# A change to a kernel

A Trainium2 kernel in raw Bass. Each change is traced through the code before it is run; then its result is given, and at the end why.

## The inputs

From the reference program:

~~~python
kernel_name = 'mk_macaron_d2_jaxref_r4_4fc705'
~~~

The reference program's inputs, by name, type and shape:

~~~text
L0_attn_x: float32 [4, 1024, 256]
L0_attn_Wqkv: float32 [768, 256]
L0_attn_bqkv: float32 [768]
L0_attn_Wpre: float32 [16, 16]
L0_attn_Wpost: float32 [16, 16]
L0_attn_Wout: float32 [256, 256]
L0_attn_bout: float32 [256]
L0_ffn_Wr: float32 [256, 8]
L0_ffn_br: float32 [8]
L0_ffn_W_up: float32 [4, 256, 682]
L0_ffn_b_up: float32 [4, 682]
L0_ffn_W_down: float32 [8, 682, 256]
L0_ffn_b_down: float32 [8, 256]
L1_attn_w_qkv: float32 [256, 768]
L1_attn_proj_matrix: float32 [16, 16, 64]
L1_attn_w_out: float32 [256, 256]
L1_attn_b_out: float32 [256]
L1_ffn_W_r: float32 [256, 256]
L1_ffn_W_k: float32 [256, 256]
L1_ffn_W_v: float32 [256, 256]
L1_ffn_mu_r: float32 [256]
L1_ffn_mu_k: float32 [256]
~~~

## The kernel

This version passes the check below. Parts that the changes do not touch are left out, as marked.

~~~python
import math
from contextlib import ExitStack, contextmanager
import concourse.bass as bass
from concourse import mybir
P = 128
ALU = mybir.AluOpType
ACT = mybir.ActivationFunctionType
F32 = mybir.dt.float32
BF16 = mybir.dt.bfloat16
I32 = mybir.dt.int32
AX_X = mybir.AxisListType.X
BATCH, SEQ, DIM = 4, 1024, 256
KC = DIM // P
TILES = BATCH * SEQ // P
# ... lines 15 to 20 left out
def chain(engine, sem):
    count = [0]
    def link(instruction):
        count[0] += 1
        instruction.then_inc(sem, 1)
        engine.wait_ge(sem, count[0])
    return link
@contextmanager
def stage_semaphores(nc, name):
    taken = []
    def sem(n):
        taken.append(nc.alloc_semaphore(name=f"{name}_{n}"))
        return taken[-1]
# ... lines 34 to 36 left out
def layernorm_stats(nc, g, name, x_in=None, copies=()):
    with ExitStack() as ctx:
        sem = ctx.enter_context(stage_semaphores(nc, name))
        x_in_done = [sem(f"x_in{b}") for b in range(BATCH)]
# ... lines 41 to 45 left out
        block = ctx.enter_context(nc.Block())
        per = TILES // BATCH
        @block.sync
        def _(sp):
            if x_in is not None:
                for b in range(BATCH):
                    sp.dma_start(g.x[:, b * per:(b + 1) * per, :],
                                 x_in[b * SEQ:(b + 1) * SEQ, :].rearrange("(t p) d -> p t d", p=P)).then_inc(x_in_done[b], 16)
            for to, source in copies:
                sp.dma_start(to, source).then_inc(copied, 16)
            if copies:
                sp.wait_ge(copied, 16 * len(copies))
        @block.vector
        def _(dve):
            nc.vector.memset(g.minus_half[:, :], -0.5).then_inc(half_set, 1)
            for t in range(TILES):
                if x_in is not None and t % per == 0:
                    dve.wait_ge(x_in_done[t // per], 16)
                nc.vector.bn_stats(g.stats[:, t, :], g.x[:, t, :]).then_inc(stats_ready, 1)
            dve.wait_ge(stats_ready, TILES)
            for t in range(TILES):
                nc.vector.bn_aggr(g.aggr[:, t, :], g.stats[:, t, :]).then_inc(aggr_ready, 1)
            dve.wait_ge(aggr_ready, TILES)
            nc.vector.tensor_scalar(g.var_eps[:, :], g.aggr[:, :, 1], LN_EPS, None, ALU.add).then_inc(variance_ready, 1)
        @block.gpsimd
        def _(pool):
            pool.wait_ge(half_set, 1)
            pool.wait_ge(variance_ready, 1)
            nc.gpsimd.tensor_tensor(g.rstd[:, :], g.var_eps[:, :], g.minus_half[:, :], ALU.pow)
# ... lines 75 to 77 left out
        sb = lambda n, s, d=F32: ctx.enter_context(nc.sbuf_tensor(n, s, d))
# ... lines 79 to 85 left out
def store(nc, g, out):
    with ExitStack() as ctx:
        sem = ctx.enter_context(stage_semaphores(nc, "out"))
        stored = sem("x_stored")
        block = ctx.enter_context(nc.Block())
        @block.sync
        def _(sp):
            per = TILES // BATCH
            for b in range(BATCH):
                sp.dma_start(out[b * SEQ:(b + 1) * SEQ, :].rearrange("(t p) d -> p t d", p=P),
                             g.x[:, b * per:(b + 1) * per, :]).then_inc(stored, 16)
            sp.wait_ge(stored, 16 * BATCH)
def channel_mix(nc, g, name, w_r, w_k, w_v, mu_r, mu_k, x_in=None):
    layernorm_stats(nc, g, f"{name}_ln", x_in)
    with ExitStack() as ctx:
        sb = lambda n, s, d=F32: ctx.enter_context(nc.sbuf_tensor(f"{name}_{n}", s, d))
        ps = lambda n, s: ctx.enter_context(nc.psum_tensor(f"{name}_{n}", s, F32))
        sem = ctx.enter_context(stage_semaphores(nc, name))
# ... lines 104 to 133 left out
        block = ctx.enter_context(nc.Block())
# ... lines 135 to 142 left out
        def _(sp):
            for n, wt in enumerate((w_r, w_k, w_v)):
                sp.dma_start(w[:, n], wt.rearrange("(c p) d -> p c d", p=P)).then_inc(weights_in, 16)
            for n, m in enumerate((mu_r, mu_k)):
                sp.dma_start(mu[:, n, :], m).then_inc(weights_in, 16)
        @block.vector
        def _(dve):
# ... lines 150 to 176 left out
            dve.sem_inc(delta_ready, 1)
# ... lines 178 to 186 left out
        def _(pool):
            def difference(n, slot):
                pool.wait_ge(xT_ready, n + 2)
                pool.wait_ge(mixed_ready, n + 1)
                nc.gpsimd.tensor_tensor(diff[:, :, :], xT[:, slot, :, 1:CHUNK + 1], xT[:, slot, :, 0:CHUNK], ALU.subtract).then_inc(diff_ready, 1)
            def step(n, slot, left):
                pool.wait_ge(krelu_ready, n + 1)
                pool.wait_ge(delta_ready, n + 1)
                nc.gpsimd.tensor_tensor(kact[:, :, :], krelu[:, :, :], krelu[:, :, :], ALU.mult).then_inc(kact_ready, 1)
                if left >= 1:
                    difference(n + 1, 1 - slot)
                pool.wait_ge(delta_ready, n + 2)
                xs = g.x[:, bass.ds(n * CT, CT), :]
                nc.gpsimd.tensor_tensor(xs, xs, delta[:, slot], ALU.add).then_inc(added, 1)
            pool.sem_inc(added, 2)
            pool.sem_inc(mixed_ready, 1)
            pool.sem_inc(kact_ready, 1)
            pool.wait_ge(edge_zero, 1)
            difference(0, 0)
            chunks(pool, step)
        @block.scalar
        def _(act):
            def copy_transposed(n, slot):
                act.wait_ge(transposed, n + 1)
                act.wait_ge(mixed_ready, n + 1)
                if slot == 0:
                    nc.scalar.copy(xT[:, 1, :, 0:1], psT[:, :, CHUNK - 1:CHUNK])
                nc.scalar.copy(xT[:, slot, :, 1:CHUNK + 1], psT[:, :, :]).then_inc(xT_ready, 1)
            def step(n, slot, left):
                if left >= 1:
                    copy_transposed(n + 1, 1 - slot)
                act.wait_ge(r_done, n + 1)
                act.wait_ge(delta_ready, n + 1)
                nc.scalar.activation(gate[:, :, :], psR[:, :, :], ACT.Sigmoid).then_inc(gate_ready, 1)
            act.sem_inc(xT_ready, 1)
            act.sem_inc(gate_ready, 1)
            copy_transposed(0, 0)
            chunks(act, step)
        @block.tensor
        def _(pe):
# ... lines 227 to 256 left out
HD = DIM // HEADS
# ... lines 258 to 270 left out
def talking_heads(nc, g, x_dram, w_qkv, b_qkv, w_pre, w_post, w_post_all, w_out, b_out, cos, sin, same_token):
    with ExitStack() as ctx:
        sb = lambda n, s, d=F32: ctx.enter_context(nc.sbuf_tensor(f"at_{n}", s, d))
        ps = lambda n, s: ctx.enter_context(nc.psum_tensor(f"at_{n}", s, F32))
        sem = ctx.enter_context(stage_semaphores(nc, "at"))
# ... lines 276 to 327 left out
        const_in = sem("const_in")
        const_ready = sem("const_ready")
# ... lines 330 to 332 left out
        x_in = sem("x_in")
# ... lines 334 to 373 left out
        block = ctx.enter_context(nc.Block())
# ... lines 375 to 396 left out
        def _(sp):
            bc = lambda a: a.partition_broadcast(P)
            for dst, src in ((wqkv[:, :, :], w_qkv.rearrange("(c p) d -> p c d", p=P)),
                             (wout[:, :, :], w_out),
                             (bqkv[:, :], bc(b_qkv)), (bout[:, :], bc(b_out)),
                             (cost[:, :, :], cos.rearrange("(t p) f -> p t f", p=P)),
                             (sint[:, :, :], sin.rearrange("(t p) f -> p t f", p=P)),
                             (wpre[:, 0, :], w_pre[0:P, :]), (wpre[:, 1, :], w_pre[P:DIM, :]),
                             (wpost16[:, :], w_post), (samet[:, :], same_token),
                             (wabs[:, :], bc(w_post_all))):
                sp.dma_start(dst, src).then_inc(const_in, 16)
            for b in range(BATCH):
                rows = x_dram[bass.ds(b * SEQ, SEQ), :].rearrange("(t p) d -> p t d", p=P)
                sp.dma_start(x[:, :, :], rows).then_inc(x_in, 16)
                sp.wait_ge(x_ready, (b + 1) * BT)
                sp.dma_start(rows, x[:, :, :]).then_inc(x_out, 16)
                sp.wait_ge(x_out, (b + 1) * 16)
        @block.vector
        def _(dve):
            for sem_ in (q_hi_done, max_done, bias_done, rsum_done, wp_part, wp_ready):
                dve.sem_inc(sem_, SLOTS)
            dve.sem_inc(a_lo_done, 2)
            dve.sem_inc(rot_read, 1)
            nc.vector.memset(minus_half[:, :], -0.5).then_inc(const_ready, 1)
            dve.wait_ge(const_in, 16 * CONSTS)
            nc.vector.tensor_scalar(wpre[:, :, :], wpre[:, :, :], SCALE, None, ALU.mult).then_inc(const_ready, 1)
            nc.vector.tensor_tensor(wpost[:, :, :], wpost16[:, :].unsqueeze(2).broadcast_to([P, HEADS, GI]),
                                    samet[:, :].rearrange("p (g i) -> p g i", i=GI), ALU.mult).then_inc(const_ready, 1)
            nc.vector.memset(ones[:, :], 1.0).then_inc(const_ready, 1)
            nc.vector.memset(vmax[:, 3:4], 0.5).then_inc(const_ready, 1)
            nc.vector.tensor_reduce(wmax[:, :], wabs[:, :], AX_X, ALU.max, apply_absolute_value=True).then_inc(const_ready, 1)
            nc.vector.tensor_tensor(wsquare[:, :, :], wqkv[:, :, 2 * DIM:], wqkv[:, :, 2 * DIM:], ALU.mult).then_inc(const_ready, 1)
            nc.vector.tensor_reduce(vmax[:, 1:2], bqkv[:, 2 * DIM:], AX_X, ALU.max, apply_absolute_value=True).then_inc(const_ready, 1)
            dve.wait_ge(const_ready, 8)
            nc.vector.tensor_scalar(unscale[:, :], wmax[:, :], HEADS / A_MAX, 1e-30, ALU.mult, ALU.max).then_inc(const_ready, 1)
            dve.wait_ge(const_ready, 9)
            nc.vector.reciprocal(rescale[:, :], unscale[:, :]).then_inc(const_ready, 1)
            dve.wait_ge(const_ready, 10)
            nc.vector.tensor_scalar(wpost[:, :, :], wpost[:, :, :], rescale[:, 0:1], P_SCALE, ALU.mult, ALU.mult).then_inc(const_ready, 1)
# ... lines 436 to 438 left out
            nc.vector.tensor_scalar(vmax[:, 2:3], vmax[:, 2:3], DIM ** 0.5, vmax[:, 1:2], ALU.mult, ALU.add).then_inc(norm_ready, 1)
# ... lines 440 to 453 left out
            def row_max(n, slot):
# ... lines 455 to 457 left out
                nc.vector.tensor_scalar(nbias[:, slot:slot + 1], nmax[:, slot:slot + 1], math.log(P_SCALE), None, ALU.add).then_inc(bias_done, 1)
# ... lines 459 to 486 left out
            with dve.Fori(0, BATCH) as b:
                dve.wait_ge(x_in, (b + 1) * 16)
# ... lines 489 to 491 left out
                dve.sem_inc(stats_waited, 1)
# ... lines 493 to 495 left out
                nc.vector.tensor_scalar(var_eps[:, :], aggr[:, :, 1], LN_EPS, None, ALU.add).then_inc(var_ready, 1)
# ... lines 497 to 506 left out
                for t in range(BT):
# ... lines 508 to 511 left out
                    nc.vector.tensor_tensor(qkv[:, :], psL[:, t % 2, 0:3 * DIM], bqkv[:, :], ALU.add).then_inc(qkv_ready, 1)
# ... lines 513 to 523 left out
                    nc.vector.tensor_tensor(rot[:, :, 1, :], rot[:, :, 1, :], rope_a[:, :, 1, :], ALU.add).then_inc(rot_ready, 1)
                    dve.wait_ge(rot_ready, (m + 1) * 2)
                    dve.sem_inc(rot_read, 1)
# ... lines 527 to 535 left out
                for t in range(BT):
                    m = b * BT + t
                    nc.vector.tensor_tensor(x[:, t, :], x[:, t, :], bout[:, :], ALU.add).then_inc(biased, 1)
                    dve.wait_ge(biased, m + 1)
                    dve.wait_ge(out_done, m + 1)
                    nc.vector.tensor_tensor(x[:, t, :], x[:, t, :], psL[:, t % 2, 0:DIM], ALU.add).then_inc(x_ready, 1)
        @block.gpsimd
        def _(pool):
            for sem_ in (q_built, p_lo_done):
                pool.sem_inc(sem_, SLOTS)
            pool.sem_inc(v_ready, 1)
            pool.wait_ge(const_ready, 11)
# ... lines 548 to 566 left out
            with pool.Fori(0, BATCH) as b:
                pool.wait_ge(var_ready, b + 1)
                nc.gpsimd.tensor_tensor(rstd[:, :], var_eps[:, :], minus_half[:, :], ALU.pow).then_inc(rstd_ready, 1)
                for t in range(BT):
# ... lines 571 to 573 left out
                    pool.sem_inc(v_waited, 1)
# ... lines 575 to 582 left out
        def _(act):
            for sem_ in (exp_done, p_hi_done):
                act.sem_inc(sem_, SLOTS)
            act.sem_inc(a_hi_done, 2)
            act.sem_inc(oT_ready, 1)
# ... lines 588 to 637 left out
        def _(pe):
            pe.sem_inc(logits_done, SLOTS)
            pe.sem_inc(mixed_done, 2 * SLOTS)
            pe.sem_inc(rot_transposed, 1)
            pe.wait_ge(const_ready, 8)
# ... lines 643 to 732 left out
FEAT = 64
# ... lines 734 to 738 left out
def linear_attention(nc, g, name, w_qkv, proj, w_out, b_out):
    layernorm_stats(nc, g, f"{name}_ln")
    with ExitStack() as ctx:
        sb = lambda n, s, d=F32: ctx.enter_context(nc.sbuf_tensor(f"{name}_{n}", s, d))
        ps = lambda n, s: ctx.enter_context(nc.psum_tensor(f"{name}_{n}", s, F32))
        sem = ctx.enter_context(stage_semaphores(nc, name))
# ... lines 745 to 769 left out
        const_in = sem("const_in")
# ... lines 771 to 796 left out
        block = ctx.enter_context(nc.Block())
# ... lines 798 to 805 left out
        def _(sp):
            sp.dma_start(wqkv[:, :, :], w_qkv.rearrange("(c p) d -> p c d", p=P)).then_inc(const_in, 16)
            sp.dma_start(wout[:, :, :], w_out.rearrange("(c p) d -> p c d", p=P)).then_inc(const_in, 16)
            sp.dma_start(bout[:, :], b_out.partition_broadcast(P)).then_inc(const_in, 16)
            sp.wait_ge(diag_zero, 1)
            for h in range(HEADS):
                c, m = h // HPC, h % HPC
                sp.dma_start(proj_diag[m * HD:(m + 1) * HD, c, m * FEAT:(m + 1) * FEAT], proj[h]).then_inc(diag_in, 16)
        on_act = lambda u: u % 2 == 0
        @block.vector
        def _(dve):
# ... lines 817 to 822 left out
            def feature(b, u):
# ... lines 824 to 829 left out
                nc.vector.scalar_tensor_tensor(into, psF[:, u % FS, :], 0.0, exped[:, u % FS, :], ALU.max, ALU.add).then_inc(psF_free, 1)
            def normalise(b, o):
# ... lines 832 to 840 left out
                dve.sem_inc(psF_free, 2)
            def add_bias(b, t):
# ... lines 843 to 846 left out
                nc.vector.tensor_tensor(delta[:, t % 2], psQ[:, s, 0:DIM], bout[:, :], ALU.add).then_inc(delta_ready, 1)
                dve.wait_ge(delta_ready, n + 1)
                dve.sem_inc(slot_free[s], 1)
            dve.sem_inc(psF_free, FS)
# ... lines 851 to 854 left out
            dve.wait_ge(const_in, 16 * 3)
# ... lines 856 to 874 left out
        def _(pool):
            pool.sem_inc(delta_free, 2)
            with pool.Fori(0, BATCH) as b:
                for t in range(BT):
                    n = b * BT + t
                    pool.wait_ge(delta_ready, n + 1)
                    xs = g.x[:, bass.ds(n, 1), :].rearrange("p a d -> p (a d)")
                    nc.gpsimd.tensor_tensor(xs, xs, delta[:, t % 2], ALU.add).then_inc(delta_free, 1)
        @block.scalar
        def _(act):
            act.sem_inc(psT_free, 1)
            act.sem_inc(slot_free[0], 1)
            act.sem_inc(slot_free[1], 1)
            act.sem_inc(exp_ready, FS)
            act.wait_ge(ones_set, 3)
            def copy_kvT(b, half):
# ... lines 891 to 893 left out
                act.sem_inc(slot_free[half], 1)
            with act.Fori(0, BATCH) as b:
                for h in range(HB):
# ... lines 897 to 899 left out
                    act.sem_inc(psT_free, 1)
                    for k in range(6):
# ... lines 902 to 912 left out
                        act.sem_inc(slot_free[u % 2], 1)
# ... lines 914 to 928 left out
                for m in range(2):
                    rows, cols = slice(m * FEAT, (m + 1) * FEAT), slice(m * HD, (m + 1) * HD)
                    for k in range(2):
# ... lines 932 to 935 left out
                        nc.scalar.copy(pick(k_sum), source[:, :, :, lo + HD:lo + V1].broadcast_to([FEAT, 2, 2, HD])).then_inc(kv_ready, 1)
                act.wait_ge(kv_ready, b * 8 + 8)
                act.sem_inc(psT_free, 1)
# ... lines 939 to 943 left out
        def _(pe):
# ... lines 945 to 956 left out
            pe.wait_ge(const_in, 16 * 3)
# ... lines 958 to 1016 left out
EXPERTS = 8
PER_GROUP = 2
FFN = int(DIM * 4 * (2.0 / 3.0))
FB = (FFN + P - 1) // P
FLAST = FFN - (FB - 1) * P
CAPACITY = TILES * P // EXPERTS
# ... lines 1023 to 1029 stand in the diff
        ps = lambda n, s: ctx.enter_context(nc.psum_tensor(f"{name}_{n}", s, F32))
        sem = ctx.enter_context(stage_semaphores(nc, name))
# ... lines 1032 to 1038 stand in the diff
        segment = sb("segment", [P, 2 * ET])
        tokp = sb("tokp", [P, 1])
        tokt = sb("tokt", [P, EXPERTS, TILES])
        xT = sb("xT", [P, 2, 4, KC, P])
        logit = sb("logit", [P, TILES, EXPERTS])
# ... lines 1044 to 1049 left out
        cand = sb("cand", [P, EXPERTS])
        kept = sb("kept", [P, EXPERTS])
        mask = sb("mask", [P, 2, EXPERTS, TILES], BF16)
        total = sb("total", [P, 2, EXPERTS, TILES])
        running = sb("running", [P, 2, EXPERTS, TILES])
# ... lines 1055 to 1069 stand in the diff
        transposed = sem("transposed")
        xT_ready = sem("xT_ready")
        routed = sem("routed")
        shifted = sem("shifted")
        exp_ready = sem("exp_ready")
        step_done = sem("dve_step")
        counted = sem("counted")
        summed = sem("summed")
# ... lines 1078 to 1086 stand in the diff
        EXP_STEPS = [64, 32, 16, 8, 4, 2, 1]
        MANTISSA = 23
# ... lines 1089 to 1095 stand in the diff
            sp.wait_ge(rows_ready, 1)
            sp.dma_start(rows_dram.rearrange("(t p) r -> p t r", p=P), g.rows[:, :, :]).then_inc(rows_out, 16)
# ... lines 1098 to 1107 stand in the diff
                    last = nc.vector.tensor_scalar(
                        g.rows[:, bass.ds(t, 1), 0:DIM].rearrange("p a d -> p (a d)"),
                        g.x[:, bass.ds(t, 1), :].rearrange("p a d -> p (a d)"),
                        g.aggr[:, bass.ds(t, 1), 0], g.rstd[:, bass.ds(t, 1)], ALU.subtract, ALU.mult)
                last.then_inc(xn_ready, 1)
            link = chain(dve, step_done)
            dve.wait_ge(routed, TILES // 4)
            link(nc.vector.tensor_tensor(logit[:, :, :], psR[:, :, :], br[:, :].unsqueeze(1).broadcast_to([P, TILES, EXPERTS]), ALU.add))
            link(nc.vector.tensor_reduce(top[:, :], logit[:, :, :], AX_X, ALU.max))
            nc.vector.tensor_tensor(logit[:, :, :], logit[:, :, :], top[:, :].unsqueeze(2).broadcast_to([P, TILES, EXPERTS]), ALU.subtract).then_inc(shifted, 1)
            dve.wait_ge(exp_ready, 1)
            link(nc.vector.tensor_reduce(top[:, :], logit[:, :, :], AX_X, ALU.add))
            link(nc.vector.reciprocal(top[:, :], top[:, :]))
            link(nc.vector.tensor_tensor(prob[:, :, :].rearrange("p e t -> p t e"), logit[:, :, :], top[:, :].unsqueeze(2).broadcast_to([P, TILES, EXPERTS]), ALU.mult))
            nc.vector.tensor_copy(g.rows[:, :, DIM:ROW], prob[:, :, :].rearrange("p e t -> p t e")).then_inc(rows_ready, 1)
            link(nc.vector.memset(thr[:, :], 2.0 ** -126))
            link(nc.vector.tensor_scalar(cand[:, :], thr[:, :], 2.0 ** EXP_STEPS[0], None, ALU.mult))
            def at_or_above():
                link(nc.vector.tensor_tensor(ge[:, :, :], prob[:, :, :], cand[:, :].unsqueeze(2).broadcast_to([P, EXPERTS, TILES]), ALU.is_ge))
                nc.vector.tensor_reduce(count[:, :], ge[:, :, :], AX_X, ALU.add).then_inc(counted, 1)
# ... lines 1128 to 1149 left out
            nc.vector.tensor_tensor(mask[:, 1], prob[:, :, :], wide, ALU.is_equal).then_inc(masks_ready, 1)
# ... lines 1151 to 1153 left out
            link(nc.vector.tensor_copy(flat(total[:, :, :, :]), psC[:, :]))
            dve.sem_inc(total_ready, 1)
            link(nc.vector.tensor_tensor_scan(flat(running[:, :, :, :]), segment[:, :], flat(total[:, :, :, :]), 0.0, ALU.mult, ALU.add))
            link(nc.vector.tensor_tensor(flat(before[:, :, :, :]), flat(running[:, :, :, :]), flat(total[:, :, :, :]), ALU.subtract))
            dve.wait_ge(prefix_done, 2)
            link(nc.vector.tensor_tensor(flat(before[:, :, :, :]), flat(before[:, :, :, :]), psC[:, :], ALU.add))
            link(nc.vector.tensor_tensor(before[:, 1], before[:, 1], running[:, 0, :, TILES - 1:TILES].broadcast_to([P, EXPERTS, TILES]), ALU.add))
            link(nc.vector.tensor_tensor(before[:, :, :, :], before[:, :, :, :], mask[:, :, :, :], ALU.mult))
            link(nc.vector.tensor_tensor(pos[:, :, :], before[:, 0], before[:, 1], ALU.add))
            link(nc.vector.tensor_tensor(hi[:, :, :], mask[:, 0], mask[:, 1], ALU.add))
            link(nc.vector.tensor_scalar(hi[:, :, :], hi[:, :, :], -BLOCKED, BLOCKED, ALU.mult, ALU.add))
            link(nc.vector.tensor_tensor(pos[:, :, :], pos[:, :, :], hi[:, :, :], ALU.add))
            link(nc.vector.tensor_scalar(hi[:, :, :], pos[:, :, :], float(P), None, ALU.is_ge))
            for k in range(2, EC):
# ... lines 1168 to 1185 stand in the diff
                for slot in range(2):
                    act.wait_ge(transposed, i * 2 + slot + 1)
                    nc.scalar.copy(xT[:, slot], psT[:, slot]).then_inc(xT_ready, 1)
            act.wait_ge(shifted, 1)
            nc.scalar.activation(logit[:, :, :], logit[:, :, :], ACT.Exp).then_inc(exp_ready, 1)
        @block.tensor
        def _(pe):
            def transposes(n, slot):
                pe.wait_ge(xn_ready, n + 1)
                for k in range(4):
# ... lines 1196 to 1202 stand in the diff
                if n + 1 < TILES // 4:
                    if n >= 1:
                        pe.wait_ge(xT_ready, n)
                    transposes(n + 1, 1 - slot)
                pe.wait_ge(xT_ready, n + 1)
                for k in range(4):
                    for c in range(KC):
                        last = nc.tensor.matmul(psR[:, n * 4 + k, :], xT[:, slot, k, c, :], wr[:, c, :], start=c == 0, stop=c == KC - 1)
                last.then_inc(routed, 1)
            for k in range(len(EXP_STEPS) + MANTISSA + 1):
                pe.wait_ge(counted, k + 1)
                nc.tensor.matmul(psC[:, 0:EXPERTS], ones_bf[:, :], count[:, :], start=True, stop=True).then_inc(summed, 1)
            pe.wait_ge(masks_ready, 2)
            flat = mask[:, :, :, :].rearrange("p m e t -> p (m e t)")
# ... lines 1217 to 1230 stand in the diff
        sem = ctx.enter_context(stage_semaphores(nc, name))
        rows = sb("rows", [P, EXPERTS * EC, ROW])
        rowsT = sb("rowsT", [P, KC, CAPACITY])
        wup = sb("wup", [P, KC, FFN])
        bup = sb("bup", [P, FB, EXPERTS // PER_GROUP])
        wdown = sb("wdown", [P, PER_GROUP, FB, DIM])
# ... lines 1237 to 1248 stand in the diff
        rowsT_ready = sem("rowsT_ready")
        up_done = sem("up_done")
        hidden_ready = sem("hidden_ready")
        down_done = sem("down_done")
# ... lines 1253 to 1265 stand in the diff
            for gr in range(GROUPS_):
                if gr:
                    sp.wait_ge(up_done, gr * PER_GROUP * FB)
                sp.dma_start(wup[:, :, :], w_up[gr].rearrange("(c p) f -> p c f", p=P)).then_inc(up_in, 16)
                for m in range(PER_GROUP):
                    e = gr * PER_GROUP + m
                    if gr:
                        sp.wait_ge(down_done, e - PER_GROUP + 1)
                    sp.dma_start(wdown[:, m, 0:FB - 1, :], w_down[e, 0:full, :].rearrange("(f p) d -> p f d", p=P)).then_inc(down_in[m], 16)
                    sp.dma_start(wdown[0:FLAST, m, FB - 1, :], w_down[e, full:FFN, :]).then_inc(down_in[m], 16)
# ... lines 1276 to 1285 stand in the diff
                    pool.wait_ge(added, e * EC * 16)
# ... lines 1287 to 1297 stand in the diff
                dve.wait_ge(down_done, e + 1)
                if e >= 2:
                    dve.wait_ge(added, (e - 1) * EC * 16)
                nc.vector.tensor_tensor(y[:, slot], psD[:, :, :], bdown[:, e, :].unsqueeze(1).broadcast_to([P, EC, DIM]), ALU.add).then_inc(y_bias, 1)
                dve.wait_ge(y_bias, e + 1)
                for k in range(EC):
                    c = e * EC + k
                    last = nc.vector.tensor_scalar(y[:, slot, k, :], y[:, slot, k, :], rows[:, c, DIM + e:DIM + e + 1], 0.5, ALU.mult, ALU.mult)
                last.then_inc(y_ready, 1)
        @block.scalar
        def _(act):
            act.wait_ge(const_in, 48)
            for e in range(EXPERTS):
                act.wait_ge(transposed, e + 1)
                nc.scalar.copy(rowsT[:, :, :], psT[:, :, :]).then_inc(rowsT_ready, 1)
                for f in range(FB):
                    n = e * FB + f
                    act.wait_ge(up_done, n + 1)
                    if e >= 2 and f == 0:
                        act.wait_ge(down_done, e - 1)
                    nc.scalar.activation(hidden[0:size(f), e % 2, f, :], psU[0:size(f), n % 2, :], ACT.Silu,
# ... lines 1319 to 1324 stand in the diff
                    pe.wait_ge(rowsT_ready, e)
                for k in range(EC):
                    for c in range(KC):
                        last = nc.tensor.transpose(psT[:, c, k * P:(k + 1) * P], rows[:, e * EC + k, c * P:(c + 1) * P], g.ident[:, :])
# ... lines 1329 to 1339 left out
            def down(e):
                pe.wait_ge(down_in[e % PER_GROUP], (e // PER_GROUP + 1) * 32)
                pe.wait_ge(hidden_ready, (e + 1) * FB)
                if e:
                    pe.wait_ge(y_ready, e)
                for k in range(EC):
                    for f in range(FB):
# ... lines 1347 to 1365 stand in the diff
        g = Common()
        g.ident = ctx.enter_context(nc.sbuf_tensor("ident", [P, P], F32))
        x_dram = nc.dram_tensor("x_scratch", [TILES * P, DIM], F32).ap()
        rows_dram = nc.dram_tensor("rows_scratch", [TILES * P, ROW], F32).ap()
        start = ((g.ident[:, :], a["ident"]), (x_dram, a["x"]))
        if "moe1" in stages:
            moe(nc, g, "moe1", a, x_dram, a["x"], rows_dram, start)
# ... lines 1373 to 1375 left out
        if "attn" in stages:
            talking_heads(nc, g, x_dram, a["Wqkv"], a["bqkv"], a["Wpre"], a["Wpost"], a["Wpost_all"], a["Wout"], a["bout"], a["cos"], a["sin"], a["same_token"])
        if "moe2" in stages:
            moe(nc, g, "moe2", a, x_dram, x_dram, rows_dram)
# ... lines 1380 to 1389 left out
def kernel(**inputs):
# ... lines 1391 to 1398 left out
    arrays = {
# ... lines 1400 to 1419 left out
        "seg": _np.tile((_np.arange(TILES) > 0).astype(f32), 2 * EXPERTS),
        "tok_p": _np.arange(P, dtype=f32)[:, None],
        "tok_t": _np.tile(_np.arange(TILES, dtype=f32), EXPERTS),
# ... lines 1423 to 1442 left out
~~~

## The check

Each version is built for the chip and then run in the instruction-level simulator with its race detector on. The run must end, and the outputs must be finite and agree with the reference within bounds. A version can fail by a data race, a semaphore race, a deadlock, NaN or inf, wrong values, a read of memory that it has not written, or a refusal by the build. The simulator fills memory that was never written with NaN and refuses most reads of bytes that still belong to an earlier tile. The race detector takes semaphore waits and drains, with what follows from them, as order. Queue order serves between TensorE's matmuls and transposes, except in the row-tile case below; on another engine it does not order a compute instruction's write after an earlier compute instruction's read, whatever the distance. It also counts as data races, when nothing orders them, two engines on one PSUM bank and 32-partition quadrant, reads included; two matmuls from different row tiles of one tiling mode into one bank and quadrant; and two Pool instructions in which different Q7 cores both read or both write the same 16 partitions, the cores being counted from each operand's start partition. A wait on an engine's compute instruction covers its earlier compute instructions. Most reads of SBUF or PSUM bytes last written under another tensor's name are refused, padding included.

## Change 1, to the kernel above

~~~diff
--- before.py
+++ after.py
@@ -1023,7 +1023,7 @@
 EC = CAPACITY // P
 ROW = DIM + EXPERTS
 BLOCKED = 4096.0
-def route(nc, g, name, w_r, b_r, rows_dram, iota128, tri, seg, tok_p, tok_t, x_in=None, copies=()):
+def route(nc, g, name, w_r, b_r, rows_dram, tri, seg, tok_p, tok_t, x_in=None, copies=()):
     layernorm_stats(nc, g, f"{name}_ln", x_in, copies)
     with ExitStack() as ctx:
         sb = lambda n, s, d=F32: ctx.enter_context(nc.sbuf_tensor(f"{name}_{n}", s, d))
@@ -1032,7 +1032,6 @@
         ET = EXPERTS * TILES
         wr = sb("wr", [P, KC, EXPERTS])
         br = sb("br", [P, EXPERTS])
-        iota_row = sb("iota_row", [P, P])
         tri_sb = sb("tri", [P, P])
         tri_bf = sb("tri_bf", [P, P], BF16)
         ones_bf = sb("ones_bf", [P, P], BF16)
@@ -1055,15 +1054,10 @@
         before = sb("before", [P, 2, EXPERTS, TILES])
         pos = sb("pos", [P, EXPERTS, TILES])
         hi = sb("hi", [P, EXPERTS, TILES])
-        low = sb("low", [P, EXPERTS, TILES])
-        low_bf = sb("low_bf", [P, EXPERTS, TILES], BF16)
-        iota_bf = sb("iota_bf", [P, P], BF16)
-        values = sb("values", [P, EXPERTS, TILES, EC, 2], BF16)
-        onehot = sb("onehot", [P, 2, TILES, P], BF16)
+        low, values = g.place, g.values
         psT = ps("psT", [P, 2, 4, KC, P])
         psR = ps("psR", [P, TILES, EXPERTS])
         psC = ps("psC", [P, 512])
-        psI = ps("psI", [P, EXPERTS, EC, 2])
         const_in = sem("const_in")
         const_ready = sem("const_ready")
         xn_ready = sem("xn_ready")
@@ -1078,9 +1072,6 @@
         masks_ready = sem("masks_ready")
         prefix_done = sem("prefix_done")
         total_ready = sem("total_ready")
-        values_ready = sem("values_ready")
-        onehot_ready = sem("onehot_ready")
-        listed = sem("listed")
         rows_ready = sem("rows_ready")
         rows_out = sem("rows_out")
         block = ctx.enter_context(nc.Block())
@@ -1089,7 +1080,7 @@
         @block.sync
         def _(sp):
             for dst, src in ((wr[:, :, :], w_r.rearrange("(c p) e -> p c e", p=P)), (br[:, :], b_r.partition_broadcast(P)),
-                             (iota_row[:, :], iota128.partition_broadcast(P)), (tri_sb[:, :], tri),
+                             (tri_sb[:, :], tri),
                              (segment[:, :], seg.partition_broadcast(P)), (tokp[:, :], tok_p),
                              (tokt[:, :, :].rearrange("p e t -> p (e t)"), tok_t.partition_broadcast(P))):
                 sp.dma_start(dst, src).then_inc(const_in, 16)
@@ -1098,10 +1089,9 @@
             sp.wait_ge(rows_out, 16)
         @block.vector
         def _(dve):
-            dve.wait_ge(const_in, 16 * 7)
+            dve.wait_ge(const_in, 16 * 6)
             nc.vector.tensor_copy(tri_bf[:, :], tri_sb[:, :]).then_inc(const_ready, 1)
             nc.vector.memset(ones_bf[:, :], 1.0).then_inc(const_ready, 1)
-            nc.vector.tensor_copy(iota_bf[:, :], iota_row[:, :]).then_inc(const_ready, 1)
             with dve.Fori(0, TILES // 4) as i:
                 for k in range(4):
                     t = i * 4 + k
@@ -1168,18 +1158,8 @@
                 link(nc.vector.scalar_tensor_tensor(hi[:, :, :], pos[:, :, :], float(k * P), hi[:, :, :], ALU.is_ge, ALU.add))
             link(nc.vector.scalar_tensor_tensor(low[:, :, :], hi[:, :, :], -float(P), pos[:, :, :], ALU.mult, ALU.add))
             for k in range(EC):
-                nc.vector.tensor_scalar(values[:, :, :, k, 0], hi[:, :, :], float(k), tokp[:, 0:1], ALU.is_equal, ALU.mult).then_inc(values_ready, 1)
-                nc.vector.scalar_tensor_tensor(values[:, :, :, k, 1], hi[:, :, :], float(k), tokt[:, :, :], ALU.is_equal, ALU.mult).then_inc(values_ready, 1)
-            link(nc.vector.tensor_scalar(low_bf[:, :, :], low[:, :, :], 2.0 * P, None, ALU.min))
-            for e in range(EXPERTS):
-                if e >= 2:
-                    dve.wait_ge(listed, e - 1)
-                nc.vector.tensor_tensor(onehot[:, e % 2], low_bf[:, e, :].unsqueeze(2).broadcast_to([P, TILES, P]),
-                                        iota_bf[:, :].unsqueeze(1).broadcast_to([P, TILES, P]), ALU.is_equal).then_inc(onehot_ready, 1)
-            dve.wait_ge(listed, EXPERTS)
-            link(nc.vector.tensor_copy(before[:, 0, :, 0:EC * 2].rearrange("p e (k v) -> p e k v", v=2), psI[:, :, :, :]))
-            got = before[:, 0, :, 0:EC * 2].rearrange("p e (k v) -> p e k v", v=2)
-            link(nc.vector.scalar_tensor_tensor(g.index[:, :].rearrange("p (e k) -> p e k", k=EC), got[:, :, :, 1], float(P), got[:, :, :, 0], ALU.mult, ALU.add))
+                nc.vector.tensor_scalar(values[:, :, :, k, 0], hi[:, :, :], float(k), tokp[:, 0:1], ALU.is_equal, ALU.mult)
+                nc.vector.scalar_tensor_tensor(values[:, :, :, k, 1], hi[:, :, :], float(k), tokt[:, :, :], ALU.is_equal, ALU.mult)
         @block.scalar
         def _(act):
             with act.Fori(0, TILES // 8) as i:
@@ -1196,7 +1176,7 @@
                     for c in range(KC):
                         last = nc.tensor.transpose(psT[:, slot, k, c, :], g.rows[:, n * 4 + k, c * P:(c + 1) * P], g.ident[:, :])
                 last.then_inc(transposed, 1)
-            pe.wait_ge(const_ready, 3)
+            pe.wait_ge(const_ready, 2)
             transposes(0, 0)
             for n in range(TILES // 4):
                 slot = n % 2
@@ -1217,14 +1197,7 @@
             nc.tensor.matmul(psC[:, :], ones_bf[:, :], flat, start=True, stop=True).then_inc(prefix_done, 1)
             pe.wait_ge(total_ready, 1)
             nc.tensor.matmul(psC[:, :], tri_bf[:, :], flat, start=True, stop=True).then_inc(prefix_done, 1)
-            pe.wait_ge(values_ready, 2 * EC)
-            for e in range(EXPERTS):
-                pe.wait_ge(onehot_ready, e + 1)
-                for t in range(TILES):
-                    last = nc.tensor.matmul(psI[:, e].rearrange("p k v -> p (k v)"), onehot[:, e % 2, t, :],
-                                            values[:, e, t].rearrange("p k v -> p (k v)"), start=t == 0, stop=t == TILES - 1)
-                last.then_inc(listed, 1)
-def experts(nc, g, name, x_dram, rows_dram, w_up, b_up, w_down, b_down):
+def experts(nc, g, name, x_dram, rows_dram, w_up, b_up, w_down, b_down, iota128):
     with ExitStack() as ctx:
         sb = lambda n, s, d=F32: ctx.enter_context(nc.sbuf_tensor(f"{name}_{n}", s, d))
         ps = lambda n, s: ctx.enter_context(nc.psum_tensor(f"{name}_{n}", s, F32))
@@ -1237,12 +1210,21 @@
         bdown = sb("bdown", [P, EXPERTS, DIM])
         hidden = sb("hidden", [P, 2, FB, CAPACITY])
         y = sb("y", [P, 2, EC, DIM])
+        iota_row = sb("iota_row", [P, P])
+        onehot = sb("onehot", [P, 2, TILES, P], BF16)
+        number = sb("number", [P, EXPERTS, EC, 2])
+        index = sb("index", [P, EXPERTS, EC], I32)
+        psI = ps("psI", [P, 2, 512])
         psT = ps("psT", [P, KC, CAPACITY])
         psU = ps("psU", [P, 2, CAPACITY])
         psD = ps("psD", [P, EC, DIM])
         const_in = sem("const_in")
         gathered = [sem(f"gathered{e}") for e in range(EXPERTS)]
-        gathered_all = sem("gathered_all")
+        iota_in = sem("iota_in")
+        onehot_ready = sem("onehot_ready")
+        listed = sem("listed")
+        number_ready = sem("number_ready")
+        index_ready = sem("index_ready")
         up_in = sem("up_in")
         down_in = [sem(f"down_in{m}") for m in range(PER_GROUP)]
         transposed = sem("transposed")
@@ -1253,13 +1235,13 @@
         y_bias = sem("y_bias")
         y_ready = sem("y_ready")
         added = sem("added")
-        credits = sem("credits")
         block = ctx.enter_context(nc.Block())
         GROUPS_ = EXPERTS // PER_GROUP
         size = lambda f: P if f < FB - 1 else FLAST
         @block.sync
         def _(sp):
             full = (FB - 1) * P
+            sp.dma_start(iota_row[:, :], iota128.partition_broadcast(P)).then_inc(iota_in, 16)
             sp.dma_start(bup[:, 0:FB - 1, :], b_up[0:full, :].rearrange("(f p) g -> p f g", p=P)).then_inc(const_in, 16)
             sp.dma_start(bup[0:FLAST, FB - 1, :], b_up[full:FFN, :]).then_inc(const_in, 16)
             sp.dma_start(bdown[:, :, :].rearrange("p e d -> p (e d)"), b_down.partition_broadcast(P)).then_inc(const_in, 16)
@@ -1276,10 +1258,11 @@
         @block.gpsimd
         def _(pool):
             for e in range(EXPERTS):
+                pool.wait_ge(index_ready, e + 1)
                 for k in range(EC):
                     c = e * EC + k
                     nc.gpsimd.indirect_dma_start(
-                        rows[:, c, :], None, rows_dram, bass.IndirectOffsetOnAxis(ap=g.index[:, c:c + 1], axis=0)).then_inc(gathered[e], 16)
+                        rows[:, c, :], None, rows_dram, bass.IndirectOffsetOnAxis(ap=index[:, e, k:k + 1], axis=0)).then_inc(gathered[e], 16)
             for e in range(EXPERTS):
                 pool.wait_ge(y_ready, e + 1)
                 if e:
@@ -1287,11 +1270,24 @@
                 for k in range(EC):
                     c = e * EC + k
                     nc.gpsimd.indirect_dma_start(
-                        x_dram, bass.IndirectOffsetOnAxis(ap=g.index[:, c:c + 1], axis=0), y[:, e % 2, k, :], None,
+                        x_dram, bass.IndirectOffsetOnAxis(ap=index[:, e, k:k + 1], axis=0), y[:, e % 2, k, :], None,
                         compute_op=ALU.add).then_inc(added, 16)
             pool.wait_ge(added, EXPERTS * EC * 16)
         @block.vector
         def _(dve):
+            dve.wait_ge(iota_in, 16)
+            for e in range(EXPERTS + 1):
+                if e < EXPERTS:
+                    if e >= 2:
+                        dve.wait_ge(listed, e - 1)
+                    nc.vector.tensor_tensor(onehot[:, e % 2], g.place[:, e, :].unsqueeze(2).broadcast_to([P, TILES, P]),
+                                            iota_row[:, :].unsqueeze(1).broadcast_to([P, TILES, P]), ALU.is_equal).then_inc(onehot_ready, 1)
+                if e >= 1:
+                    dve.wait_ge(listed, e)
+                    nc.vector.tensor_copy(number[:, e - 1], psI[:, (e - 1) % 2, 0:EC * 2].rearrange("p (k v) -> p k v", v=2)).then_inc(number_ready, 1)
+                    dve.wait_ge(number_ready, e)
+                    nc.vector.scalar_tensor_tensor(index[:, e - 1, :], number[:, e - 1, :, 1], float(P), number[:, e - 1, :, 0],
+                                                   ALU.mult, ALU.add).then_inc(index_ready, 1)
             dve.wait_ge(const_in, 48)
             for e in range(EXPERTS):
                 slot = e % 2
@@ -1319,6 +1315,14 @@
                                          bias=bup[0:size(f), f, e // PER_GROUP:e // PER_GROUP + 1]).then_inc(hidden_ready, 1)
         @block.tensor
         def _(pe):
+            def make_list(e):
+                pe.wait_ge(onehot_ready, e + 1)
+                if e >= 2:
+                    pe.wait_ge(number_ready, e - 1)
+                for t in range(TILES):
+                    last = nc.tensor.matmul(psI[:, e % 2, 0:EC * 2], onehot[:, e % 2, t, :],
+                                            g.values[:, e, t].rearrange("p k v -> p (k v)"), start=t == 0, stop=t == TILES - 1)
+                last.then_inc(listed, 1)
             def take(e):
                 pe.wait_ge(gathered[e], EC * 16)
                 if e:
@@ -1347,19 +1351,29 @@
                         last = nc.tensor.matmul(psD[:, k, :], hidden[0:size(f), e % 2, f, k * P:(k + 1) * P], wdown[0:size(f), e % PER_GROUP, f, :],
                                                 start=f == 0, stop=f == FB - 1)
                 last.then_inc(down_done, 1)
+            make_list(0)
+            make_list(1)
             take(0)
+            make_list(2)
             up(0)
             for e in range(EXPERTS):
+                if e == 0:
+                    make_list(3)
+                    make_list(4)
                 if e + 1 < EXPERTS:
                     take(e + 1)
                     up(e + 1)
+                if e == 0:
+                    for later in range(5, EXPERTS):
+                        make_list(later)
                 down(e)
 def moe(nc, g, name, a, x_dram, x_from, rows_dram, copies=()):
     with ExitStack() as ctx:
-        g.index = ctx.enter_context(nc.sbuf_tensor(f"{name}_index", [P, EXPERTS * EC], I32))
+        g.place = ctx.enter_context(nc.sbuf_tensor(f"{name}_place", [P, EXPERTS, TILES], F32))
+        g.values = ctx.enter_context(nc.sbuf_tensor(f"{name}_values", [P, EXPERTS, TILES, EC, 2], BF16))
         with residual(nc, g, name), nc.sbuf_tensor(f"{name}_gather_rows", [P, TILES, ROW], F32) as g.rows:
-            route(nc, g, f"{name}_r", a["Wr"], a["br"], rows_dram, a["iota"], a["tri"], a["seg"], a["tok_p"], a["tok_t"], x_from, copies)
-        experts(nc, g, f"{name}_x", x_dram, rows_dram, a["W_up"], a["b_up"], a["W_down"], a["b_down"])
+            route(nc, g, f"{name}_r", a["Wr"], a["br"], rows_dram, a["tri"], a["seg"], a["tok_p"], a["tok_t"], x_from, copies)
+        experts(nc, g, f"{name}_x", x_dram, rows_dram, a["W_up"], a["b_up"], a["W_down"], a["b_down"], a["iota"])
 ALL_STAGES = ("moe1", "attn", "moe2", "mix1", "lin", "mix2")
 def program(nc, a, out, stages=ALL_STAGES):
     with ExitStack() as ctx:
~~~

### Trace

1. The diff, in order.
   - `route` loses `iota128`, `iota_row`, `low_bf`, `iota_bf`, `onehot`, `psI` and three semaphores. `low` and `values` become `g.place` (F32) and `g.values` (BF16).
   - One DMA goes. The `const_in` wait drops from 7 to 6 transfers, and PE's `const_ready` wait from 3 to 2.
   - The `values` writes lose their increments. The list building leaves the end of `route`.
   - `experts` gains `iota_row`, `onehot`, `number`, `index`, a two-slot `psI` and five semaphores. `gathered_all` and `credits` go.
   - Pool waits on `index_ready`, and DVE gains a nine-trip loop.
   - PE gains `make_list`, interleaved with `take`, `up` and `down`.
   - `moe` allocates `g.place` and `g.values` outside `residual`, and the calls change.

2. Constants. TILES = 4·1024/128 = 32, CAPACITY = 32·128/8 = 512, EC = 4, ROW = 264, FFN = 682, FB = 6, FLAST = 42. The remaining route DMAs are `wr`, `br`, `tri_sb`, `segment`, `tokp` and `tokt`: six, which matches `16 * 6`. `const_ready` is incremented by the `tri_bf` copy and the `ones_bf` memset: two. Both counts agree. The calls match the new signatures position by position: `a["tri"]` follows `rows_dram`, and `a["iota"]` comes last.

3. Does `experts` fit? SBUF grows by 512 + 16384 + 256 + 128 bytes, plus 1024 + 4096 for the two kept tensors. The known stage tensors come to 113968 bytes, or about 117 KiB with those two, far below the limit. PSUM: `psI` 2·512·4 = 4096, `psT` 2·512·4 = 4096, `psU` 4096, `psD` 4·256·4 = 4096. The sum is 16384 bytes, exactly the 16 KiB per partition given by the Trainium skill's PSUM page. Each tensor is a whole two banks, so nothing straddles. The other stages' `ps` tensors are entered on their own ExitStacks, and `route` returns before `experts` begins. It fits without a spare byte.

4. Who writes `g.place` and `g.values` before the first read? `link(nc.vector.scalar_tensor_tensor(low[:, :, :], ...` fills all [P, 8, 32]. The loop `for k in range(EC)` writes `values[:, :, :, k, 0]` and `[..., k, 1]` for k = 0..3, so every byte is written under the same name. `hi` was linked before these reads, and `tokp` and `tokt` are covered by `const_in`.
   The writes now carry no increment, and PE reads `g.values` in the next stage. Is that ordered? Between them lies the end of route's `nc.Block()`. The same boundary orders `g.rstd`: `nc.gpsimd.tensor_tensor(g.rstd[:, :], ...` has no increment. The three omitted lines after it hold at least the head of the next function, whose body starts with `sb = lambda`, and DVE in `route` reads `g.rstd` with no semaphore of its own. The printed passing kernel therefore depends on the block's end as a completion boundary, and the new access crosses it in the same way. This closes for place and values.

5. Numerics without `low_bf`. For a listed token pos is 0..511, `hi` is 0..3, and low = pos − 128·hi is 0..127. For a blocked token pos is at least 4096, `hi` = 3, and low is at least 3712. Compared in F32 with the iota row, a blocked token never matches, so the dropped `min` with 256 is not needed. `onehot` holds 0 or 1 in BF16. `values` holds at most 127, exact in BF16. Accumulation is F32. The index formula, 128·number[...,1] + number[...,0], is the old one.

6. DVE loop by hand.
   - e = 0: writes onehot slot 0, `onehot_ready` 1.
   - e = 1: writes slot 1, count 2; waits `listed` 1; copies psI[0] to number[0], `number_ready` 1; waits for it; writes index[0], `index_ready` 1.
   - e = 2: waits `listed` 1, rewrites slot 0, count 3; waits `listed` 2; copies psI[1].
   - e = 5: waits `listed` 4 before rewriting slot 1, which list 3 read; then `listed` 5 for psI[0], which holds list 4.
   - e = 8: no onehot; waits `listed` 8; copies psI[1], which holds list 7.

   Each reuse of `onehot` waits for its last PE reader, and that reader had waited on the earlier write.

7. Does PE meet DVE in a `psI` bank? `make_list(e)` writes bank e % 2 after `number_ready` reaches e − 1, which is the copy of list e − 2 from that bank. For e = 2 that is 1, number[0] copied; for e = 7 it is 6, number[5] copied. DVE reads a bank only after `listed`, incremented on the last matmul. The two slots are separate 2 KiB banks, so PE in one and DVE in the other do not collide. Each group starts alone in its bank at t = 0, so no other `start` clears its bits. Operands are both BF16, output [128, 8] F32. Only columns 0:8 are read, and those are written.

8. Deadlock? PE runs lists 0 and 1, needing `onehot_ready` 2; DVE reaches 2 with no wait on `listed`. `take(0)` needs `gathered[0]` 64, hence `index_ready` 1, hence `listed` 1, already issued. `make_list(2)` needs onehot 3 and number 1, available. `up(0)` has its body left out. Its printed partner, the ACT loop, needs `const_in`, `transposed` and `up_done`; for e = 0 nothing from DVE. Lists 3 and 4 need onehot 4 and 5, which DVE writes after `listed` 2 and 3. `take(1)` needs `index_ready` 2, from list 1. `up(1)` needs no `down`, since ACT's condition is `e >= 2`. Lists 5 to 7 then run before `down(0)`, and DVE leaves its loop at `listed` 8 before it waits on `down_done` 1. Pool issues all gathers by `index_ready` 8 and only then waits on `y_ready` 1. SP's weight waits name `up_done` 12 and `down_done`, produced in that order. No cycle.

9. Is `index` safe for the DMAs? Each gather follows `pool.wait_ge(index_ready, e + 1)`, attached to the writing instruction. The column `index[:, e, k:k + 1]` is [P, 1] I32 like the old one, and is never rewritten before the scatter. `rows_dram` is complete through `sp.wait_ge(rows_out, 16)`.

10. Remaining places. `iota_in` has one DMA and a wait of 16; the three `bup` and `bdown` DMAs still give `const_in` 48. The removed semaphores have no printed user. `wide`, `up` and the semaphore cleanup are partly left out. New operands: DVE reads one PSUM input in the copy, Pool reads none, and the F32 is_equal to BF16 stays in SBUF.

11. Weighing: no fault was met. The riskiest new access is PE's read of `g.values` after unincremented writes, closed by the end of route's block just as for `g.rstd`. Next is the psI ping-pong, closed by `pe.wait_ge(number_ready, e - 1)`. The forecast is a pass.

Verdict before the run: it passes the check (chance of passing: 89 in 100).

### Result

The version passed the check.

## Why change 1 passed

A near version was refused by the build:

~~~text
AssertionError: tensor_tensor on nc.gpsimd: is_equal with in0 dt.float32, in1 dt.float32 and out dt.bfloat16 has no Pool-engine datapath: with a floating-point out the Pool engine runs only pow, or add, subtract and mult on floating-point inputs (neuron-cc: NCC_IBIR766 "the Pool engine only supports pow/add/subtract/mult for float TensorTensor", or NCC_IXCG966 / NCC_IXCG083 when in0 is a 32- or 64-bit integer); use nc.vector.tensor_tensor
  line 1370, in moe: route(nc, g, f"{name}_r", a["Wr"], a["br"], rows_dram, a["iota"], a["tri"], a["seg"], a["tok_p"], a["tok_t"], x_from, copies)
  line 1186, in route: @block.gpsimd
  line 1191, in _: place_match(pool, nc.gpsimd, e)
[cut]
~~~

From that version to this one (the hunks that bear on the fault; 13 others are left out):

~~~diff
--- before.py
+++ after.py
@@ -1078,17 +1073,7 @@
         prefix_done = sem("prefix_done")
         total_ready = sem("total_ready")
-        values_ready = sem("values_ready")
-        low_ready = sem("low_ready")
-        onehot_ready = [sem(f"onehot_ready{e}") for e in range(EXPERTS)]
-        listed = sem("listed")
         rows_ready = sem("rows_ready")
         rows_out = sem("rows_out")
         block = ctx.enter_context(nc.Block())
-        on_pool = lambda e: e % 3 == 1
-        def place_match(engine, op, e):
-            if e >= ONEHOTS:
-                engine.wait_ge(listed, e - ONEHOTS + 1)
-            op.tensor_tensor(onehot[:, e % ONEHOTS], low[:, e, :].unsqueeze(2).broadcast_to([P, TILES, P]),
-                             iota_row[:, :].unsqueeze(1).broadcast_to([P, TILES, P]), ALU.is_equal).then_inc(onehot_ready[e], 1)
         EXP_STEPS = [64, 32, 16, 8, 4, 2, 1]
         MANTISSA = 23
@@ -1174,20 +1159,6 @@
             link(nc.vector.scalar_tensor_tensor(low[:, :, :], hi[:, :, :], -float(P), pos[:, :, :], ALU.mult, ALU.add))
             for k in range(EC):
-                nc.vector.tensor_scalar(values[:, :, :, k, 0], hi[:, :, :], float(k), tokp[:, 0:1], ALU.is_equal, ALU.mult).then_inc(values_ready, 1)
-                nc.vector.scalar_tensor_tensor(values[:, :, :, k, 1], hi[:, :, :], float(k), tokt[:, :, :], ALU.is_equal, ALU.mult).then_inc(values_ready, 1)
-            dve.sem_inc(low_ready, 1)
-            for e in range(EXPERTS):
-                if not on_pool(e):
-                    place_match(dve, nc.vector, e)
-            dve.wait_ge(listed, EXPERTS)
-            link(nc.vector.tensor_copy(before[:, 0, :, 0:EC * 2].rearrange("p e (k v) -> p e k v", v=2), psI[:, :, :, :]))
-            got = before[:, 0, :, 0:EC * 2].rearrange("p e (k v) -> p e k v", v=2)
-            link(nc.vector.scalar_tensor_tensor(g.index[:, :].rearrange("p (e k) -> p e k", k=EC), got[:, :, :, 1], float(P), got[:, :, :, 0], ALU.mult, ALU.add))
-        @block.gpsimd
-        def _(pool):
-            pool.wait_ge(low_ready, 1)
-            for e in range(EXPERTS):
-                if on_pool(e):
-                    place_match(pool, nc.gpsimd, e)
+                nc.vector.tensor_scalar(values[:, :, :, k, 0], hi[:, :, :], float(k), tokp[:, 0:1], ALU.is_equal, ALU.mult)
+                nc.vector.scalar_tensor_tensor(values[:, :, :, k, 1], hi[:, :, :], float(k), tokt[:, :, :], ALU.is_equal, ALU.mult)
         @block.scalar
         def _(act):
@@ -1297,9 +1271,22 @@
                     c = e * EC + k
                     nc.gpsimd.indirect_dma_start(
-                        x_dram, bass.IndirectOffsetOnAxis(ap=g.index[:, c:c + 1], axis=0), y[:, e % 2, k, :], None,
+                        x_dram, bass.IndirectOffsetOnAxis(ap=index[:, e, k:k + 1], axis=0), y[:, e % 2, k, :], None,
                         compute_op=ALU.add).then_inc(added, 16)
             pool.wait_ge(added, EXPERTS * EC * 16)
         @block.vector
         def _(dve):
+            dve.wait_ge(iota_in, 16)
+            for e in range(EXPERTS + 1):
+                if e < EXPERTS:
+                    if e >= 2:
+                        dve.wait_ge(listed, e - 1)
+                    nc.vector.tensor_tensor(onehot[:, e % 2], g.place[:, e, :].unsqueeze(2).broadcast_to([P, TILES, P]),
+                                            iota_row[:, :].unsqueeze(1).broadcast_to([P, TILES, P]), ALU.is_equal).then_inc(onehot_ready, 1)
+                if e >= 1:
+                    dve.wait_ge(listed, e)
+                    nc.vector.tensor_copy(number[:, e - 1], psI[:, (e - 1) % 2, 0:EC * 2].rearrange("p (k v) -> p k v", v=2)).then_inc(number_ready, 1)
+                    dve.wait_ge(number_ready, e)
+                    nc.vector.scalar_tensor_tensor(index[:, e - 1, :], number[:, e - 1, :, 1], float(P), number[:, e - 1, :, 0],
+                                                   ALU.mult, ALU.add).then_inc(index_ready, 1)
             dve.wait_ge(const_in, 48)
             for e in range(EXPERTS):
~~~

The place most easily broken is the engine that builds the match rows. This version issues `nc.vector.tensor_tensor(onehot[:, e % 2], ...` with `ALU.is_equal`, on F32 `g.place` and `iota_row`, into a BF16 `onehot`.

The near version sent the same comparison to Pool for e = 1, 4 and 7, through `on_pool = lambda e: e % 3 == 1` and `place_match(pool, nc.gpsimd, e)`. Its build stopped there. The deciding rule comes from the message: with a floating-point output, `tensor_tensor` on Pool runs only pow, or add, subtract and mult on floating-point inputs. The Pool `tensor_tensor` calls that stay in the printed lines are pow, subtract, mult and add.

Moving the lists into `experts` then rests on its handshakes. DVE rewrites an `onehot` slot only after `dve.wait_ge(listed, e - 1)`. PE reuses a `psI` bank only after `pe.wait_ge(number_ready, e - 1)`. A gather starts only after `pool.wait_ge(index_ready, e + 1)`.

The `values` writes lost their increments, but PE now reads them in a later block. That the block's end orders this is likely: its lines are not all printed, and the pass shows it for the simulator. The near run stopped in the build, so it tests none of these orders.

On a chip. No chip run of this version is shown, and a pass in the simulator leaves that open.

The trace in hindsight. Steps 6 to 8 decided it: slot reuse, bank reuse and the order of lists against takes were followed to real counts.

Step 3 is false in "about 117 KiB with those two": 113968 + 1024 + 4096 = 119088 bytes, about 116.3 KiB. Its 16384 bytes of PSUM recount correctly.

Step 4 rested on the left-out ends of blocks and argued from `g.rstd`; the result settles that order in the simulator. Step 8 rested on the left-out body of `up`; the result settles that nothing hangs.

Step 10 noted that the comparison "stays in SBUF" but did not test the engine rule that refused the near version.

To carry over. When one-hot building moves between engines or stages, check that the comparison and its dtypes are legal on the issuing engine. Then check that each reused slot and PSUM bank waits for its last reader.
